# A change to a kernel

A Trainium2 kernel in Tile for eight cores. Each change is traced through the code before it is run; then its result is given, and at the end why.

## The inputs

From the reference program:

~~~python
kernel_name = 'mk_vit_tower_d1_tok_img512_r4_fbbe28'
~~~

The reference program's inputs, by name, type and shape, before any split over the cores:

~~~text
x: bfloat16 [8, 1, 128, 128]
L0_tok_W1_w: bfloat16 [128, 256]
L0_tok_W1_b: bfloat16 [128]
L0_tok_W1_sw: bfloat16 [128, 256]
L0_tok_W1_sb: bfloat16 [128]
L0_tok_W2_w: bfloat16 [128, 256]
L0_tok_W2_b: bfloat16 [128]
L0_tok_W2_sw: bfloat16 [128, 256]
L0_tok_W2_sb: bfloat16 [128]
L0_tok_W3_w: bfloat16 [128, 128]
L0_tok_W3_b: bfloat16 [128]
L0_tok_eps_in1: bfloat16 [256]
L0_tok_eps_out1: bfloat16 [128]
L0_tok_eps_in2: bfloat16 [256]
L0_tok_eps_out2: bfloat16 [128]
L0_attn_Wqkv: bfloat16 [384, 128]
L0_attn_bqkv: bfloat16 [384]
L0_attn_Wproj: bfloat16 [128, 128]
L0_attn_bproj: bfloat16 [128]
L0_ffn_ln_g: bfloat16 [128]
L0_ffn_ln_b: bfloat16 [128]
L0_ffn_wg_group: bfloat16 [128, 4]
L0_ffn_wg_inner: bfloat16 [4, 128, 8]
L0_ffn_W1: bfloat16 [4, 8, 128, 512]
L0_ffn_b1: bfloat16 [4, 8, 512]
L0_ffn_W2: bfloat16 [4, 8, 512, 128]
L0_ffn_b2: bfloat16 [4, 8, 128]
L0_ffn_gln_g: bfloat16 [4, 128]
L0_ffn_gln_b: bfloat16 [4, 128]
~~~

## The kernel

This version passes the check below.

~~~python
import math
import ml_dtypes
import numpy as np
from concourse import bass, mybir
BF = mybir.dt.bfloat16
F32 = mybir.dt.float32
A = mybir.ActivationFunctionType
OP = mybir.AluOpType
AX = mybir.AxisListType
EPS = 1e-5
EPS2 = EPS * EPS / (1 + EPS)
def input_shard_spec():
    g = ("core_a", "core_b")
    return {
        "x": (("core_a", "core_b", "hbm"), None, None, None),
        "L0_ffn_W1": (g, "hbm", None, None),
        "L0_ffn_W2": (g, "hbm", None, None),
        "L0_ffn_b1": (g, "hbm", None),
        "L0_ffn_b2": (g, "hbm", None),
    }
def _hilo(a):
    hi = a.astype(ml_dtypes.bfloat16)
    lo = (a - hi.astype(np.float64)).astype(ml_dtypes.bfloat16)
    return hi, lo
def _consts():
    bf = ml_dtypes.bfloat16
    perm = np.zeros((128, 128))
    for i in range(64):
        perm[2 * i, 2 * i + 1] = -1.0
        perm[2 * i + 1, 2 * i] = 1.0
    pos = np.arange(64, dtype=np.float64)[:, None]
    div = np.exp(np.arange(0, 128, 2, dtype=np.float64) * (-math.log(10000.0) / 128))
    pe = np.stack([np.sin(pos * div), np.cos(pos * div)], -1).reshape(64, 128)
    h1, l1 = _hilo((pe - pe.mean(1, keepdims=True)).T)
    h2, l2 = _hilo(pe)
    c1 = np.concatenate([perm.T.astype(bf), h1, l1, np.concatenate([h2, l2], 0)], 1).astype(bf)
    fr = 1.0 / 10000.0 ** (np.arange(0, 16, 2, dtype=np.float64) / 16)
    th = np.outer(np.arange(64, dtype=np.float64), fr)
    idx = (np.arange(128) % 16) // 2
    m0 = np.arange(128) % 32 < 16
    cf = np.zeros((128, 132), np.float32)
    cf[:, 0:64] = np.cos(th)[:, idx].T
    cf[:, 64:128] = np.sin(th)[:, idx].T
    cf[:, 128] = 0.25 * m0
    cf[:, 129] = 0.25 * ~m0
    cf[:, 130] = np.where(m0, math.log(0.25), -200.0)
    cf[:, 131] = np.where(m0, -200.0, math.log(0.25))
    return c1, cf
def kernel(tc, ins, outs):
    nc = tc.nc
    T, V, S, G, SP = nc.tensor, nc.vector, nc.scalar, nc.gpsimd, nc.sync
    out = outs[0]
    c1_d, cf_d = [nc.inline_tensor(a, name=n) for a, n in zip(_consts(), ("c1", "cf"))]
    i_ = lambda n: ins["L0_" + n]
    col = lambda d: d.rearrange("(c p) -> p c", p=128)
    with (
        tc.manual_schedule(),
        tc.sbuf_pool(name="sb", bufs=1) as pool,
        tc.psum_pool(name="ps", bufs=1) as pp,
    ):
        def sb(shape, dt, name):
            return pool.tile(shape, dt, name=name)
        def mm(o, l, r, start=True, stop=True, **k):
            return T.matmul(o, l, r, start=start, stop=stop, **k)
        bc = lambda ap, n: ap.to_broadcast([128, n])
        zall = sb([128, 8, 64], BF, "zall")
        wall = nc.dram_tensor("wall", [32, 8, 64], BF)
        recs = [sb([128, 8, 64], BF, f"rec{e}") for e in range(4)]
        every = sb([64, 8, 128], BF, "every")
        hct_ = pp.tile([128, 512], F32, name="hct")
        res_ = pp.tile([128, 512], F32, name="res")
        hct, res = hct_[:, 0:64], res_[0:64, 0:128]
        def bank(pl, name, tag, bufs):
            return pl.tile([128, 512], F32, name=name, tag=tag, bufs=bufs)
        xt = sb([8, 8, 256], BF, "xt")
        cc1 = sb([128, 640], BF, "cc1")
        cen, eye = cc1[:, 0:128], cc1[:, 128:256]
        cf = sb([128, 132], F32, "cf")
        w1 = sb([128, 256], BF, "w1")
        w2 = sb([128, 256], BF, "w2")
        sw1 = sb([128, 256], BF, "sw1")
        sw2 = sb([128, 256], BF, "sw2")
        eps = sb([128, 6], BF, "eps")
        bb = sb([128, 2], BF, "bb")
        sbb = sb([128, 2], BF, "sbb")
        w3 = sb([128, 128], BF, "w3")
        wqkv = sb([128, 3, 128], BF, "wqkv")
        wproj = sb([128, 128], BF, "wproj")
        bcols = sb([128, 5], BF, "bcols")
        wgi = sb([128, 4, 8], BF, "wgi")
        wgg = sb([128, 4], BF, "wgg")
        lng = sb([128, 2], BF, "lng")
        glng = sb([128, 4], BF, "glng")
        glnb = sb([40, 128], BF, "glnb")
        fw1 = sb([128, 4, 512], BF, "fw1")
        fw2 = sb([128, 4, 4, 128], BF, "fw2")
        fb1 = sb([128, 4, 4], BF, "fb1")
        fb2 = sb([128, 4], BF, "fb2")
        S.preload_act_table_set("natural_log_exp_and_others")
        onesb = sb([128, 128], BF, "onesb")
        V.memset(onesb[:], 1.0)
        G.dma_start(out=eps[:, 2:4], in_=col(i_("tok_eps_in2")))
        G.affine_select(
            out=eye, in_=onesb[:], pattern=[[-1, 128]], compare_op=OP.is_equal, fill=0.0, base=0, channel_multiplier=1
        )
        for k in range(2):
            G.dma_start(out=sbb[:, k : k + 1], in_=col(i_(f"tok_W{k + 1}_sb")))
            G.dma_start(out=bb[:, k : k + 1], in_=col(i_(f"tok_W{k + 1}_b")))
        G.dma_start(out=cc1[:, 256:640], in_=c1_d[:, :])
        G.dma_start(out=bcols[:, 1:4], in_=col(i_("attn_bqkv")))
        G.dma_start(out=bcols[:, 0:1], in_=col(i_("tok_W3_b")))
        ld = lambda o, i: SP.dma_start(out=o, in_=i)
        ld(eps[:, 4:5], col(i_("tok_eps_out1")))
        ld(eps[:, 5:6], col(i_("tok_eps_out2")))
        ld(eps[:, 0:2], col(i_("tok_eps_in1")))
        ld(xt[:].rearrange("b a (r c) -> b (a r) c", c=16), ins["x"][0, 0].rearrange("h (b c) -> b h c", c=16))
        ld(w1[:], i_("tok_W1_w")[:, :])
        ld(sw1[:], i_("tok_W1_sw")[:, :])
        ld(w2[:], i_("tok_W2_w")[:, :])
        ld(sw2[:], i_("tok_W2_sw")[:, :])
        ld(w3[:], i_("tok_W3_w")[:, :])
        ld(wqkv[:], i_("attn_Wqkv").rearrange("(t p) c -> p t c", p=128))
        ld(cf[:], cf_d[:, :])
        ld(wproj[:], i_("attn_Wproj")[:, :])
        ld(bcols[:, 4:5], col(i_("attn_bproj")))
        ld(lng[:, 0:1], col(i_("ffn_ln_g")))
        ld(lng[:, 1:2], col(i_("ffn_ln_b")))
        ld(wgi[:], i_("ffn_wg_inner").rearrange("g d e -> d g e"))
        ld(wgg[:], i_("ffn_wg_group")[:, :])
        ld(fw1[:], i_("ffn_W1").rearrange("a b d h -> d (a b) h"))
        ld(fb1[:], i_("ffn_b1").rearrange("a b (p c) -> p (a b) c", c=4))
        ld(fw2[:], i_("ffn_W2").rearrange("a b (p c) d -> p (a b) c d", c=4))
        ld(fb2[:], i_("ffn_b2").rearrange("a b d -> d (a b)"))
        ld(glng[:], i_("ffn_gln_g").rearrange("g d -> d g"))
        V.memset(glnb[:], 0.0)
        ld(glnb[32:36, :], i_("ffn_gln_b")[:, :])
        pid = SP.partition_id()
        epsc = sb([128, 3], F32, "epsc")
        V.memset(epsc[:, 0:1], EPS)
        V.memset(epsc[:, 1:2], EPS2)
        V.memset(epsc[:, 2:3], 2.0**-60)
        epsr = sb([1, 2], F32, "epsr")
        V.memset(epsr[:, 0:1], EPS2)
        V.memset(epsr[:, 1:2], EPS)
        onef = sb([1, 64], F32, "onef")
        V.memset(onef[:], 1.0)
        onesn = sb([128, 64], BF, "onesn")
        V.memset(onesn[:], -1.0)
        onesd = sb([128, 128], BF, "onesd")
        V.memset(onesd[:], 1.0 / 128)
        browb = sb([64, 40], F32, "browb")
        V.memset(browb[:], 0.0)
        V.memset(browb[:, 36:40], -1e30)
        gwall = sb([128, 40], F32, "gwall")
        V.memset(gwall[:], 0.0)
        vblk = sb([128, 640], BF, "vblk")
        oblk = sb([128, 640], BF, "oblk")
        V.memset(vblk[:], 0.0)
        V.memset(oblk[:], 0.0)
        def blk(tl, s2):
            v = tl[s2 * 64 : s2 * 64 + 64, :].rearrange("p (a x) -> p a x", x=320)[:, :, s2 * 32 : s2 * 32 + 288]
            return v.rearrange("p a (t y) -> p a t y", y=144)[:, :, :, 0:16]
        for s2 in range(2):
            V.memset(blk(oblk, s2), 1.0)
        V.tensor_scalar(out=cen, in0=eye, scalar1=-1.0 / 128, scalar2=None, op0=OP.add)
        eye2 = sb([128, 64], BF, "eye2")
        V.tensor_tensor(out=eye2[:], in0=eye[:, 0:64], in1=eye[:, 64:128], op=OP.add)
        eyef = sb([128, 128], F32, "eyef")
        V.tensor_copy(eyef[:], eye)
        dms = []
        def dm(n):
            for _ in range(n):
                mm(res_[:, 128:256], eye, eye, start=not dms, skip_group_check=True)
                dms.append(1)
        pxy_cm = tc.psum_pool(name="pxy", bufs=1)
        pxy = pxy_cm.__enter__()
        xb = lambda n: bank(pxy, n, "x", 1)
        yb = lambda n: bank(pxy, n, "y", 1)
        pa_cm = tc.psum_pool(name="pa", bufs=1)
        pa = pa_cm.__enter__()
        dm(19)
        ab = sb([128, 6], F32, "ab")
        fe = sb([128, 6], F32, "fe")
        V.scalar_tensor_tensor(out=ab[:], in0=eps[:], scalar=-1.0, in1=eps[:], op0=OP.mult, op1=OP.max)
        S.activation(ab[:], ab[:], A.Ln, bias=epsc[:, 2:3])
        S.activation(ab[:], ab[:], A.Exp, scale=-0.5)
        S.preload_act_table_set("mish")
        px_ = xb("px")
        px = px_[:, 0:128].rearrange("p (c t) -> p c t", c=2)
        for c in range(2):
            for k in range(8):
                mm(px[:, c, k * 8 : k * 8 + 8], xt[:, k, c * 128 : (c + 1) * 128], eye[:8, :8])
        xT = sb([128, 2, 64], BF, "xT")
        V.tensor_tensor(out=fe[:], in0=ab[:], in1=eps[:], op=OP.mult)
        deo = sb([128, 2, 128], BF, "deo")
        for j in range(2):
            V.tensor_scalar(out=deo[:, j, :], in0=eye, scalar1=fe[:, 4 + j : 5 + j], scalar2=None, op0=OP.mult)
        V.tensor_copy(xT[:], px)
        wT = sb([128, 2, 2, 2, 128], BF, "wT")
        def tr(n, m, rh):
            d = bank(pa, n, "w", 4)[:, 0:256].rearrange("p (c h) -> p c h", c=2)
            for c in range(2):
                mm(d[:, c, :], m[:, c * 128 : (c + 1) * 128], rh)
            return d
        def scaled(o, d, j):
            V.tensor_tensor(
                out=o, in0=d, in1=fe[:, 2 * j : 2 * j + 2].unsqueeze(2).to_broadcast([128, 2, 128]), op=OP.mult
            )
        d0 = tr("pw0", w1, eye)
        V.tensor_copy(wT[:, 0, 0], d0)
        dm(2)
        d1 = tr("psw0", sw1, deo[:, 0, :])
        dm(2)
        d2 = tr("pw1", w2, eye)
        bn = sb([128, 2], F32, "bn")
        scaled(wT[:, 0, 1], d1, 0)
        S.activation(wT[:, 1, 0], d2, A.Copy)
        d3 = tr("psw1", sw2, deo[:, 1, :])
        for j in range(2):
            V.scalar_tensor_tensor(
                out=bn[:, j : j + 1], in0=sbb[:, j : j + 1], scalar=fe[:, 4 + j : 5 + j], in1=bb[:, j : j + 1],
                op0=OP.mult, op1=OP.add,
            )
        scaled(wT[:, 1, 1], d3, 1)
        def linear(j, g_):
            for k in range(2):
                for c in range(2):
                    mm(g_, wT[:, j, k, c, :], xT[:, c, :], start=k + c == 0, stop=k + c == 2)
            return g_
        dm(2)
        pg0 = linear(0, yb("pg0")[:, 0:64])
        gate = sb([128, 64], F32, "gate")
        S.activation(gate[:], pg0, A.Mish, bias=bn[:, 0:1])
        S.preload_act_table_set("natural_log_exp_and_others")
        p3 = bank(pa, "p3", "w", 4)
        mm(p3[:, 0:256], w3[:], cc1[:, 0:256])
        pg1 = linear(1, xb("pg1")[:, 0:64])
        w3T = sb([128, 2, 128], BF, "w3T")
        V.tensor_copy(w3T[:].rearrange("p a b -> p (a b)"), p3[:, 0:256])
        wqT = sb([128, 5, 128], BF, "wqT")
        mm(hct, eye, cc1[:, 384:448], stop=False)
        mm(hct, eye, cc1[:, 448:512], start=False, stop=False)
        pq = [bank(pa, f"pq{t}", "w", 4) for t in range(2)]
        mm(pq[0][:, 0:256], wqkv[:, 0, :], cc1[:, 128:384])
        mm(pq[1][:, 0:256], wqkv[:, 1, :], cc1[:, 128:384])
        mm(hct, cen, bc(bcols[:, 0:1], 64), start=False, stop=False)
        xi = sb([128, 64], BF, "xi")
        V.scalar_tensor_tensor(out=xi[:], in0=pg1, scalar=bn[:, 1:2], in1=gate[:], op0=OP.add, op1=OP.mult)
        mm(hct, w3T[:, 0, :], xi[:], start=False)
        V.tensor_copy(wqT[:, 0:2, :].rearrange("p a b -> p (a b)"), pq[0][:, 0:256])
        pb = bank(pa, "pb", "w", 4)[:, 0:4].rearrange("p (a b) -> p a b", a=2)
        for ty in range(2):
            mm(pb[:, ty, :], cc1[:, 128 + ty * 128 : 256 + ty * 128], bcols[:, 1:3])
        hs = sb([128, 64], BF, "hs")
        V.tensor_copy(hs[:], hct)
        S.activation(wqT[:, 2:4, :].rearrange("p a b -> p (a b)"), pq[1][:, 0:256], A.Copy)
        sq = sb([128, 64], BF, "sq")
        V.tensor_tensor(out=sq[:], in0=hs[:], in1=hs[:], op=OP.mult)
        pbm = sb([128, 3, 2], F32, "pbm")
        V.tensor_tensor(
            out=pbm[:, 0:2, :], in0=pb[:, :, 0].unsqueeze(1).to_broadcast([128, 2, 2]),
            in1=cf[:, 128:130].unsqueeze(2).to_broadcast([128, 2, 2]), op=OP.mult,
        )
        V.tensor_copy(pbm[:, 2, :], pb[:, :, 1])
        rbq = sb([128, 2, 64], BF, "rbq")
        rbt = sb([128, 2, 2, 64], F32, "rbt")
        G.tensor_tensor(
            out=rbt[:], in0=cf[:, 0:128].rearrange("p (k c) -> p k c", k=2).unsqueeze(1).to_broadcast([128, 2, 2, 64]),
            in1=pbm[:, 0:2, :].unsqueeze(3).to_broadcast([128, 2, 2, 64]), op=OP.mult,
        )
        G.tensor_tensor(out=rbq[:], in0=rbt[:, :, 0, :], in1=rbt[:, :, 1, :], op=OP.add)
        pa_cm.__exit__(None, None, None)
        pb_cm = tc.psum_pool(name="pb", bufs=1, reuse_waits="tile")
        pbp = pb_cm.__enter__()
        PS = pbp.tile([128, 4, 512], F32, name="PS")
        pv = xb("pv")[:, 0:64]
        mm(pv, onesd[:], sq[:])
        pqk_ = yb("pqk")
        pqk = pqk_[:, 0:256].rearrange("p (a b t) -> p a b t", a=2, b=2)
        for qk in range(2):
            for ty in range(2):
                mm(pqk[:, ty, qk, :], wqT[:, 2 * qk + ty, :], hs[:])
        dm(4)
        lnv = sb([128, 64], F32, "lnv")
        rsm = sb([128, 3, 64], F32, "rsm")
        S.activation(lnv[:], pv, A.Ln, bias=epsc[:, 0:1])
        S.activation(rsm[:, 2, :], lnv[:], A.Exp, scale=-0.5)
        for t in range(2):
            S.activation(rsm[:, t, :], lnv[:], A.Exp, scale=-0.5, bias=cf[:, 130 + t : 131 + t])
        rt = sb([128, 2, 2, 64], F32, "rt")
        cs = cf[:, 0:128].rearrange("p (a b) -> p a b", a=2)
        V.tensor_tensor(out=rt[:], in0=pqk, in1=cs.unsqueeze(2).to_broadcast([128, 2, 2, 64]), op=OP.mult)
        rbk0 = sb([128, 64], F32, "rbk0")
        rbk = sb([128, 64], F32, "rbk")
        V.tensor_scalar(out=rbk0[:], in0=cf[:, 0:64], scalar1=pbm[:, 2, 0:1], scalar2=None, op0=OP.mult)
        rot = sb([128, 2, 64], F32, "rot")
        V.tensor_tensor(out=rot[:], in0=rt[:, 0], in1=rt[:, 1], op=OP.add)
        V.scalar_tensor_tensor(
            out=rbk[:], in0=cf[:, 64:128], scalar=pbm[:, 2, 1:2], in1=rbk0[:], op0=OP.mult, op1=OP.add
        )
        km = sb([128, 64], F32, "km")
        kr = sb([128, 64], BF, "kr")
        qm = sb([128, 2, 64], BF, "qm")
        V.tensor_tensor(out=km[:], in0=rot[:, 1, :], in1=rsm[:, 2, :], op=OP.mult)
        V.tensor_tensor(
            out=qm[:], in0=rot[:, 0, :].unsqueeze(1).to_broadcast([128, 2, 64]), in1=rsm[:, 0:2, :], op=OP.mult
        )
        V.tensor_tensor(out=kr[:], in0=km[:], in1=rbk[:], op=OP.add)
        qmf = qm[:].rearrange("p a b -> p (a b)")
        rbqf = rbq[:].rearrange("p a b -> p (a b)")
        dm(8)
        pn = lambda s: PS[:, s, 0:64]
        pt = lambda s: PS[(s % 2) * 64 : (s % 2) * 64 + 64, s // 2, 128:256]
        rows = lambda s: slice(32 * s, 32 * s + 32)
        for s in range(4):
            mm(pn(s), qmf[rows(s), :], kr[rows(s), :], stop=False, tile_position=(32 * s, 0))
        for s in range(4):
            mm(pn(s), rbqf[rows(s), :], kr[rows(s), :], start=False, tile_position=(32 * s, 0))
        aT = sb([128, 2, 64], BF, "aT")
        V.tensor_tensor(
            out=aT[:], in0=hs[:].unsqueeze(1).to_broadcast([128, 2, 64]),
            in1=rsm[:, 2, :].unsqueeze(1).to_broadcast([128, 2, 64]), op=OP.mult,
        )
        pwv = xb("pwv")
        mm(pwv[:, 0:128], wqkv[:, 2, :], eye)
        pw = yb("pw")
        mm(pw[:, 0:256], wproj[:], cc1[:, 0:256])
        S.activation(wqT[:, 4, :], pwv[:, 0:128], A.Copy)
        wpT = sb([128, 2, 128], BF, "wpT")
        mx = sb([128, 4], F32, "mx")
        V.reduce_max(out=mx[:], in_=PS[:, :, 0:64], axis=AX.X)
        dm(3)
        for s in range(4):
            mm(pt(s), kr[rows(s), :], qmf[rows(s), :], stop=False, tile_position=(32 * s, 64 * (s % 2)))
        for s in range(4):
            mm(pt(s), kr[rows(s), :], rbqf[rows(s), :], start=False, stop=False, tile_position=(32 * s, 64 * (s % 2)))
        dmx = [sb([128, 128], BF, f"dmx{s}") for s in range(4)]
        for s in range(4):
            if s < 3:
                V.tensor_scalar(out=dmx[s][:], in0=eye, scalar1=mx[:, s : s + 1], scalar2=None, op0=OP.mult)
            else:
                S.activation(dmx[s][:], eye, A.Copy, scale=mx[:, s : s + 1])
        pvv = xb("pvv")
        mm(pvv[:, 0:128], aT[:].rearrange("p a b -> p (a b)"), wqT[:, 4, :])
        for s in range(4):
            mm(pt(s), onesn[:], dmx[s][:], start=False, tile_position=(0, 64 * (s % 2)))
        S.activation(wpT[:].rearrange("p a b -> p (a b)"), pw[:, 0:256], A.Copy)
        for s2 in range(2):
            src = pvv[s2 * 64 : s2 * 64 + 64, 0:128].rearrange("p (a x t d) -> p a x t d", a=2, x=2, t=2)[:, :, s2]
            V.tensor_copy(blk(vblk, s2), src)
        pT = sb([128, 2, 2, 64], BF, "pT")
        S.activation(pT[:].rearrange("p a t q -> p a (t q)"), PS[:, 0:2, 128:256], A.Exp)
        mm(hct, cen, bc(bcols[:, 4:5], 64), start=False, stop=False, skip_group_check=True)
        mm(hct, wpT[:, 0, :], bc(bcols[:, 3:4], 64), start=False, stop=False, skip_group_check=True)
        mm(res, eye2[:], cc1[:, 512:640], stop=False)
        for b in (0, 4):
            mm(res, bc(bcols[:, b : b + 1], 64), eye, start=False, stop=False)
        mm(res, bc(bcols[:, 3:4], 64), wpT[:, 1, :], start=False, stop=False)
        mm(res, xi[:], w3T[:, 1, :], start=False, stop=False)
        pz, po = xb("pz")[:, 0:64], yb("po")[:, 0:64]
        for o, bl in ((pz, oblk), (po, vblk)):
            for j in range(4):
                mm(o, bl[:, j * 128 : (j + 1) * 128], pT[:, j // 2, j % 2, :], start=j == 0, stop=j == 3)
        rz = sb([128, 64], F32, "rz")
        V.reciprocal(out=rz[:], in_=pz)
        oT = sb([128, 64], BF, "oT")
        V.tensor_tensor(out=oT[:], in0=po, in1=rz[:], op=OP.mult)
        mm(PS[0:64, 2, 0:32], bc(lng[:, 1:2], 64), wgi[:].rearrange("p a b -> p (a b)"))
        S.activation(browb[:, 0:32], PS[0:64, 2, 0:32], A.Copy)
        dm(13)
        mm(hct, wpT[:, 0, :], oT[:], start=False, skip_group_check=True)
        mm(res, oT[:], wpT[:, 1, :], start=False, stop=False)
        gsc = sb([128, 1], F32, "gsc")
        V.tensor_scalar(out=gsc[:], in0=lng[:, 0:1], scalar1=(1 + EPS) ** -0.5, scalar2=None, op0=OP.mult)
        V.tensor_copy(gwall[:, 32:36], wgg[:])
        V.tensor_scalar(
            out=gwall[:, 0:32], in0=wgi[:].rearrange("p a b -> p (a b)"), scalar1=gsc[:], scalar2=None, op0=OP.mult
        )
        pb_cm.__exit__(None, None, None)
        pxy_cm.__exit__(None, None, None)
        pc_cm = tc.psum_pool(name="pc", bufs=1, reuse_waits="tile")
        pc = pc_cm.__enter__()
        hbank = lambda n: bank(pc, n, "h", 3)
        ybank = lambda n: bank(pc, n, "y", 3)
        sq2 = sb([128, 64], BF, "sq2")
        S.activation(sq2[:], hct, A.Square)
        hs2 = sb([128, 64], F32, "hs2")
        V.tensor_copy(hs2[:], hct)
        pv2 = ybank("pv2")[:, 0:64]
        pvn = ybank("pvn")[0:64, 0:2]
        mm(pvn, onef[:], epsr[:], stop=False)
        dm(2)
        mm(pv2, onesd[:], sq2[:])
        mm(pvn, sq2[:], onesd[:, 0:2], start=False)
        r2 = sb([128, 64], F32, "r2")
        rn = sb([64, 2], F32, "rn")
        S.activation(r2[:], pv2, A.Ln, bias=epsc[:, 1:2])
        S.activation(r2[:], r2[:], A.Exp, scale=-0.5)
        S.activation(rn[:], pvn, A.Ln)
        S.activation(rn[:], rn[:], A.Exp, scale=-0.5)
        plr = ybank("plr")[0:64, 0:40]
        mm(plr, hs2[:], gwall[:])
        pfr = hbank("pfr")[0:64, 0:128]
        mm(pfr, hs2[:], eyef[:])
        zT = sb([128, 64], BF, "zT")
        V.scalar_tensor_tensor(out=zT[:], in0=hs2[:], scalar=gsc[:], in1=r2[:], op0=OP.mult, op1=OP.mult)
        fr = sb([64, 128], BF, "fr")
        S.activation(fr[:], pfr, A.Copy, scale=rn[:, 1:2])
        G.tensor_copy(sb([128, 2], F32, "fence0")[:], bcols[:, 1:3])
        with tc.collective(
            replica_groups=[list(range(8))],
            shared_outs=[zall[:], wall[:, :, :], every[:]] + [r[:] for r in recs],
            sems=7,
        ) as cc:
            dg = sb([128, 4, 128], BF, "dg")
            G.tensor_tensor(
                out=dg[:], in0=eye.unsqueeze(1).to_broadcast([128, 4, 128]),
                in1=glng[:].unsqueeze(2).to_broadcast([128, 4, 128]), op=OP.mult,
            )
            inc = cc.remote_dma_broadcast_einops(zall[:], zT[:], remote_sem=cc.sems[0], repeat="R p f -> S p R f")
            cc.wait_inc(cc.sems[0], inc, acquire=[zall[:]])
            lg = sb([64, 5, 8], F32, "lg")
            lgf = lg[:].rearrange("p a b -> p (a b)")
            V.scalar_tensor_tensor(
                out=lgf[:, 0:32], in0=plr[:, 0:32], scalar=rn[:, 0:1], in1=browb[:, 0:32], op0=OP.mult, op1=OP.add
            )
            V.scalar_tensor_tensor(
                out=lgf[:, 32:40], in0=plr[:, 32:40], scalar=rn[:, 1:2], in1=browb[:, 32:40], op0=OP.mult, op1=OP.add
            )
            pb1 = hbank("pb1")[:, 0:16]
            w1v = fw1[:].rearrange("p e (h c) -> p e c h", c=4)
            for e in range(4):
                for c in range(4):
                    mm(pb1[:, e * 4 + c : e * 4 + c + 1], w1v[:, e, c, :], lng[:, 1:2])
            pcg = hbank("pcg")
            mm(pcg[:], cen, dg[:].rearrange("p g d -> p (g d)"))
            mm(res, eye[0:64, 0:64], fr[:], start=False, stop=False)
            dm(10)
            m8 = sb([64, 5, 8], F32, "m8")
            for i in range(5):
                V.max(out=m8[:, i, :], in_=lg[:, i, :])
            dl = sb([64, 45], F32, "dl")
            V.tensor_tensor(
                out=dl[:, 0:40].rearrange("p (a b) -> p a b", a=5), in0=lg[:], in1=m8[:, :, 0:1].to_broadcast([64, 5, 8]),
                op=OP.subtract,
            )
            V.tensor_tensor(out=dl[:, 40:45], in0=m8[:, :, 1], in1=m8[:, :, 0], op=OP.subtract)
            ex = sb([64, 45], F32, "ex")
            S.activation(ex[:], dl[:], A.Exp)
            mk = sb([64, 5, 8], F32, "mk")
            V.tensor_tensor(out=mk[:], in0=lg[:], in1=m8[:, :, 1:2].to_broadcast([64, 5, 8]), op=OP.is_ge)
            fb2f = sb([128, 4], F32, "fb2f")
            V.tensor_copy(fb2f[:], fb2[:])
            fb1f = sb([128, 4, 4], F32, "fb1f")
            V.tensor_tensor(out=fb1f[:], in0=pb1.rearrange("p (e c) -> p e c", e=4), in1=fb1[:], op=OP.add)
            cg = sb([128, 512], BF, "cg")
            S.activation(cg[:], pcg[:], A.Copy)
            sm = sb([64, 5], F32, "sm")
            V.tensor_scalar(out=sm[:], in0=ex[:, 40:45], scalar1=1.0, scalar2=None, op0=OP.add)
            V.tensor_tensor(out=mk[:], in0=ex[:, 0:40].rearrange("p (a b) -> p a b", a=5), in1=mk[:], op=OP.mult)
            V.reciprocal(out=sm[:], in_=sm[:])
            wt = sb([64, 5, 8], BF, "wt")
            V.tensor_tensor(out=wt[:], in0=mk[:], in1=sm[:].unsqueeze(2).to_broadcast([64, 5, 8]), op=OP.mult)
            gwn = sb([64, 4], F32, "gwn")
            V.tensor_tensor(out=gwn[:], in0=mk[:, 4, 0:4], in1=sm[:, 4:5].to_broadcast([64, 4]), op=OP.mult)
            zf = zall[:].rearrange("p a b -> p (a b)")
            iwb = sb([128, 4, 512], BF, "iwb")
            hb = [[sb([128, 512], BF, f"h{e}_{c}") for c in range(4)] for e in range(4)]
            ys = {}
            nh = [0]
            def hnext(n):
                nh[0] += 1
                return hct_[:] if nh[0] % 4 == 0 else hbank(n)[:]
            def up(e, c, on_act):
                ph = hnext(f"ph{e}{c}")
                mm(ph, w1v[:, e, c, :], zf)
                if on_act:
                    S.activation(hb[e][c][:], ph, A.Relu, bias=fb1f[:, e, c : c + 1])
                else:
                    V.tensor_scalar(
                        out=hb[e][c][:], in0=ph, scalar1=fb1f[:, e, c : c + 1], scalar2=0.0, op0=OP.add, op1=OP.max
                    )
            def down(e):
                if e < 3:
                    ys[e] = [(ybank(f"py{e}")[:], 0, 512)]
                else:
                    ys[e] = [(ybank("py3a")[:, 0:256], 0, 256), (hct_[:, 0:256], 256, 512)]
                for y, lo, hi in ys[e]:
                    for c in range(4):
                        mm(y, fw2[:, e, c, :], hb[e][c][:, lo:hi], start=c == 0, stop=c == 3)
            def send(e):
                se = sb([128, 8, 64], BF, f"se{e}")
                for y, lo, hi in ys[e]:
                    V.scalar_tensor_tensor(
                        out=se[:].rearrange("p a b -> p (a b)")[:, lo:hi], in0=y, scalar=fb2f[:, e : e + 1],
                        in1=iwb[:, e, lo:hi], op0=OP.add, op1=OP.mult,
                    )
                inc = cc.remote_dma_broadcast_einops(
                    recs[e][:], se[:], remote_sem=cc.sems[2 + e], rearrange="R p S f -> S p R f"
                )
                cc.wait_inc(cc.sems[2 + e], inc, acquire=[recs[e][:]])
            up(0, 0, True)
            up(0, 1, True)
            up(0, 2, True)
            pwt = ybank("pwt")[0:40, 0:64]
            mm(pwt, wt[:].rearrange("p a b -> p (a b)"), eye[:64, :64])
            wtT = sb([40, 64], BF, "wtT")
            V.tensor_copy(wtT[:], pwt)
            inc = cc.remote_dma_broadcast_einops(
                wall[:, :, :], wtT[0:32, :], remote_sem=cc.sems[1], repeat="R p f -> S p R f"
            )
            cc.wait_inc(cc.sems[1], inc, acquire=[wall[:, :, :]])
            for e in range(4):
                SP.dma_start(
                    out=iwb[:, e, :],
                    in_=wall[bass.ds(pid * 4 + e, 1), :, :].rearrange("e r t -> e (r t)").to_broadcast([128, 512]),
                )
            up(0, 3, False)
            up(1, 0, True)
            up(1, 1, False)
            up(1, 2, True)
            up(1, 3, False)
            down(0)
            up(2, 0, True)
            up(2, 1, False)
            up(2, 2, True)
            up(2, 3, True)
            down(1)
            send(0)
            up(3, 0, True)
            up(3, 1, True)
            up(3, 2, False)
            up(3, 3, True)
            down(2)
            send(1)
            send(2)
            down(3)
            send(3)
            py = hbank("pyc")[:, 0:256].rearrange("p (g t) -> p g t", g=4)
            pn_ = hbank("pnat")
            mm(py, cen, zT[:].unsqueeze(1).to_broadcast([128, 4, 64]), stop=False)
            mm(py, cen, bc(lng[:, 1:2], 256), start=False, stop=False)
            mm(pn_[0:64, :], zT[:], cg[:], stop=False)
            mm(pn_[0:64, :], bc(lng[:, 1:2], 64), cg[:], start=False)
            mm(res, wtT[:], glnb[:], start=False, stop=False)
            for e in range(4):
                for h in range(2):
                    mm(py, cen, recs[e][:, h::2, :], start=False, stop=e == 3 and h == 1)
                for j in range(8):
                    g = j // 2
                    mm(
                        pn_[0:64, g * 128 : g * 128 + 128], recs[e][:, j, :], cg[:, g * 128 : g * 128 + 128],
                        start=False, skip_group_check=True,
                    )
            sq3 = sb([128, 4, 64], BF, "sq3")
            S.activation(sq3[:], py, A.Square)
            nb = sb([64, 4, 128], BF, "nb")
            V.tensor_copy(nb[:].rearrange("p g d -> p (g d)"), pn_[0:64, :])
            pv3 = hbank("pv3")[0:64, 0:4]
            for g in range(4):
                mm(pv3[:, g : g + 1], sq3[:, g, :], onesd[:, 0:1])
            r3 = sb([64, 4], F32, "r3")
            S.activation(r3[:], pv3, A.Ln, bias=epsc[0:64, 0:1])
            S.activation(r3[:], r3[:], A.Exp, scale=-0.5)
            dr = [sb([64, 64], BF, f"dr{g}") for g in range(4)]
            for g in range(4):
                V.tensor_scalar(
                    out=dr[g][:], in0=eye[0:64, 0:64], scalar1=r3[:, g : g + 1], scalar2=gwn[:, g : g + 1],
                    op0=OP.mult, op1=OP.mult,
                )
                mm(res, dr[g][:], nb[:, g, :], start=False, stop=g == 3)
            fin = sb([64, 128], BF, "fin")
            V.tensor_copy(fin[:], res)
            inc = cc.remote_dma_broadcast_einops(every[:], fin[:], remote_sem=cc.sems[6], repeat="R p f -> S p R f")
            cc.wait_inc(cc.sems[6], inc, acquire=[every[:]])
            for h in range(2):
                SP.dma_start(out=out[4 * h : 4 * h + 4].rearrange("b t d -> t b d"), in_=every[:, 4 * h : 4 * h + 4, :])
        pc_cm.__exit__(None, None, None)
~~~

## The check

Each version is built for the chip and then run in the instruction-level simulator with its race detector on. The run must end, and the outputs must be finite and agree with the reference within bounds. A version can fail by a data race, a semaphore race, a deadlock, NaN or inf, wrong values, a read of memory that it has not written, or a refusal by the build. The simulator fills memory that was never written with NaN and refuses most reads of bytes that still belong to an earlier tile. Tile gives a tile its slot at its first write; tiles of one tag take their slots in the order in which the code first writes them, while other ready work may be reordered; a deadlock over slots is found when the kernel is built.

## Change 1, to the kernel above

~~~diff
--- before.py
+++ after.py
@@ -412,11 +412,6 @@
             shared_outs=[zall[:], wall[:, :, :], every[:]] + [r[:] for r in recs],
             sems=7,
         ) as cc:
-            dg = sb([128, 4, 128], BF, "dg")
-            G.tensor_tensor(
-                out=dg[:], in0=eye.unsqueeze(1).to_broadcast([128, 4, 128]),
-                in1=glng[:].unsqueeze(2).to_broadcast([128, 4, 128]), op=OP.mult,
-            )
             inc = cc.remote_dma_broadcast_einops(zall[:], zT[:], remote_sem=cc.sems[0], repeat="R p f -> S p R f")
             cc.wait_inc(cc.sems[0], inc, acquire=[zall[:]])
             lg = sb([64, 5, 8], F32, "lg")
@@ -432,8 +427,6 @@
             for e in range(4):
                 for c in range(4):
                     mm(pb1[:, e * 4 + c : e * 4 + c + 1], w1v[:, e, c, :], lng[:, 1:2])
-            pcg = hbank("pcg")
-            mm(pcg[:], cen, dg[:].rearrange("p g d -> p (g d)"))
             mm(res, eye[0:64, 0:64], fr[:], start=False, stop=False)
             dm(10)
             m8 = sb([64, 5, 8], F32, "m8")
@@ -451,18 +444,16 @@
             V.tensor_tensor(out=mk[:], in0=lg[:], in1=m8[:, :, 1:2].to_broadcast([64, 5, 8]), op=OP.is_ge)
             fb2f = sb([128, 4], F32, "fb2f")
             V.tensor_copy(fb2f[:], fb2[:])
+            glngf = sb([128, 4], F32, "glngf")
+            V.tensor_copy(glngf[:], glng[:])
             fb1f = sb([128, 4, 4], F32, "fb1f")
             V.tensor_tensor(out=fb1f[:], in0=pb1.rearrange("p (e c) -> p e c", e=4), in1=fb1[:], op=OP.add)
-            cg = sb([128, 512], BF, "cg")
-            S.activation(cg[:], pcg[:], A.Copy)
             sm = sb([64, 5], F32, "sm")
             V.tensor_scalar(out=sm[:], in0=ex[:, 40:45], scalar1=1.0, scalar2=None, op0=OP.add)
             V.tensor_tensor(out=mk[:], in0=ex[:, 0:40].rearrange("p (a b) -> p a b", a=5), in1=mk[:], op=OP.mult)
             V.reciprocal(out=sm[:], in_=sm[:])
             wt = sb([64, 5, 8], BF, "wt")
             V.tensor_tensor(out=wt[:], in0=mk[:], in1=sm[:].unsqueeze(2).to_broadcast([64, 5, 8]), op=OP.mult)
-            gwn = sb([64, 4], F32, "gwn")
-            V.tensor_tensor(out=gwn[:], in0=mk[:, 4, 0:4], in1=sm[:, 4:5].to_broadcast([64, 4]), op=OP.mult)
             zf = zall[:].rearrange("p a b -> p (a b)")
             iwb = sb([128, 4, 512], BF, "iwb")
             hb = [[sb([128, 512], BF, f"h{e}_{c}") for c in range(4)] for e in range(4)]
@@ -536,39 +527,33 @@
             send(2)
             down(3)
             send(3)
+            pgb = hbank("pgb")[:, 0:256].rearrange("p (g t) -> p g t", g=4)
+            gwb = sb([128, 4, 64], F32, "gwb")
+            for g in range(4):
+                mm(pgb[:, g, :], eye[0:40, 32 + g : 33 + g].to_broadcast([40, 128]), wtT[:])
+            for g in range(4):
+                S.activation(gwb[:, g, :], pgb[:, g, :], A.Copy, scale=glngf[:, g : g + 1])
+            send(3)
             py = hbank("pyc")[:, 0:256].rearrange("p (g t) -> p g t", g=4)
-            pn_ = hbank("pnat")
             mm(py, cen, zT[:].unsqueeze(1).to_broadcast([128, 4, 64]), stop=False)
             mm(py, cen, bc(lng[:, 1:2], 256), start=False, stop=False)
-            mm(pn_[0:64, :], zT[:], cg[:], stop=False)
-            mm(pn_[0:64, :], bc(lng[:, 1:2], 64), cg[:], start=False)
-            mm(res, wtT[:], glnb[:], start=False, stop=False)
             for e in range(4):
                 for h in range(2):
                     mm(py, cen, recs[e][:, h::2, :], start=False, stop=e == 3 and h == 1)
-                for j in range(8):
-                    g = j // 2
-                    mm(
-                        pn_[0:64, g * 128 : g * 128 + 128], recs[e][:, j, :], cg[:, g * 128 : g * 128 + 128],
-                        start=False, skip_group_check=True,
-                    )
             sq3 = sb([128, 4, 64], BF, "sq3")
             S.activation(sq3[:], py, A.Square)
-            nb = sb([64, 4, 128], BF, "nb")
-            V.tensor_copy(nb[:].rearrange("p g d -> p (g d)"), pn_[0:64, :])
-            pv3 = hbank("pv3")[0:64, 0:4]
+            yg = sb([128, 4, 64], F32, "yg")
+            V.tensor_tensor(out=yg[:], in0=py, in1=gwb[:], op=OP.mult)
+            pv3 = hbank("pv3")[:, 0:256].rearrange("p (g t) -> p g t", g=4)
+            mm(res, wtT[:], glnb[:], start=False, stop=False)
+            mm(pv3, onesd[:], sq3[:])
+            r3 = sb([128, 4, 64], F32, "r3")
+            S.activation(r3[:], pv3, A.Ln, bias=epsc[:, 0:1])
+            S.activation(r3[:], r3[:], A.Exp, scale=-0.5)
+            tg = sb([128, 4, 64], BF, "tg")
+            V.tensor_tensor(out=tg[:], in0=yg[:], in1=r3[:], op=OP.mult)
             for g in range(4):
-                mm(pv3[:, g : g + 1], sq3[:, g, :], onesd[:, 0:1])
-            r3 = sb([64, 4], F32, "r3")
-            S.activation(r3[:], pv3, A.Ln, bias=epsc[0:64, 0:1])
-            S.activation(r3[:], r3[:], A.Exp, scale=-0.5)
-            dr = [sb([64, 64], BF, f"dr{g}") for g in range(4)]
-            for g in range(4):
-                V.tensor_scalar(
-                    out=dr[g][:], in0=eye[0:64, 0:64], scalar1=r3[:, g : g + 1], scalar2=gwn[:, g : g + 1],
-                    op0=OP.mult, op1=OP.mult,
-                )
-                mm(res, dr[g][:], nb[:, g, :], start=False, stop=g == 3)
+                mm(res, tg[:, g, :], eye, start=False, stop=g == 3)
             fin = sb([64, 128], BF, "fin")
             V.tensor_copy(fin[:], res)
             inc = cc.remote_dma_broadcast_einops(every[:], fin[:], remote_sem=cc.sems[6], repeat="R p f -> S p R f")
~~~

### Trace

1. The hunks in order.
 - Hunk 1 removes `dg` and its GpSimd multiply.
 - Hunk 2 removes the `pcg` tile (tag "h") and its matmul.
 - Hunk 3 adds `glngf` [128,4] F32 and removes `cg` and `gwn`.
 - Hunk 4, after the kept `send(3)`, adds `pgb` (tag "h"), `gwb`, eight instructions on them, and a further `send(3)`. That call touches `se3`, `recs[3]` and `cc.sems[5]`.
 - Hunk 4 also removes `pn_`, `nb`, `dr` and the token-major matmuls. It adds `yg`, a [128,4,64] `pv3` and `r3`, `tg`, and four matmuls into `res`.

2. Removed names. `dg`, `pcg`, `cg`, `gwn`, `pn_`, `nb` and `dr` have no reader left in the changed text. `glng` is now read only by `V.tensor_copy(glngf[:], glng[:])`, after its load. No wait disappears apart from those that Tile would have generated for the removed accesses. `mk` still feeds `wt`.

3. Is `pgb` legal and right? The stationary operand is `eye[0:40, 32 + g : 33 + g].to_broadcast([40, 128])` and the moving one is `wtT[:]`, [40,64]. So K=40, M=128, N=64, with both operands bf16 from partition 0. For g=0 the column selects row 32 of `wtT`; for g=3 it selects row 35. Columns 32 to 39 of `wt` are the group row `[:, 4, :]`, so rows 32 to 35 hold the four group weights that `gwn` held, now rounded to bf16. All 40 rows of `wtT` are written by `V.tensor_copy(wtT[:], pwt)`. The rounding is of the same size as that already applied to the inner weights.

4. Does each of the four matmuls, with start true, wipe its neighbours in the bank? The Trainium skill's PSUM page says that `first_mm` clears bits over the 2 KiB bank, not data. Columns g*64 to g*64+63 are disjoint and none is accumulated onto later, so all four results survive. ScalarE then writes `gwb[:, g, :]` with a [128,1] scale, the form already used for `fr`.

5. Slots of tag "h": `pgb`, `pyc` and `pv3` are first written in that order with three buffers. The preceding `ph` tiles are released by the Relu reads. `pgb` is freed by the four copies, which need only `glngf` and `pgb`. Dropping `pcg` and `pnat` reduces pressure, and no cycle appears here.

6. New normalisation. `py` is [128 d, 4 g, 64 t], centred by `cen`. `sq3` is its square, and `mm(pv3, onesd[:], sq3[:])` gives the mean over d, replicated on all 128 partitions, with 256 columns in one bank. `r3 = exp(-0.5*ln(var+EPS))`, using `epsc[:, 0:1]` on 128 partitions. `yg = py*gwb` has one PSUM input, and `tg = yg*r3`. `mm(res, tg[:, g, :], eye)` has lhsT [128,64] and rhs [128,128], giving [64,128] as `res` requires. Bias through `glnb` stays, once, before the g loop, and `stop=g == 3` closes the group. The arithmetic equals the old formula.

7. Space: the removed 1 KiB tiles `dg`, `cg` and `nb` roughly balance `gwb`, `yg`, `r3` and `tg`; growth is about 1 KiB per partition at most.

8. Now the second `send(3)`. Its local reads: `ys[3]` is `(ybank("py3a")[:, 0:256], 0, 256), (hct_[:, 0:256], 256, 512)`. Is `py3a` still alive? No tag "y" tile is first written after it, so its slot is not taken. `hct_` is last written by `down(3)`; no `up` follows. `iwb[:, 3, :]` and `fb2f` are unchanged. The second `se3` thus gets the same values as the first.

9. The `se3` slot: `sb` passes only a name in a pool of one buffer, so the second `se3` shares the first one's slot if the tag follows the name. Its write must wait until the first broadcast has read the slot, which does not depend on the second call. That gives ordering rather than a cycle. Whether the builder objects to a repeated name is not shown.

10. The semaphore. Every other semaphore in the block has one broadcast and one wait: sems 0, 1, 2, 3, 4 and 6. `sems=7` gives exactly one per exchange. With the change, index 2+3=5 carries two broadcasts from each of eight cores and two `cc.wait_inc(cc.sems[2 + e], inc, acquire=[recs[e][:]])` on each core.

11. Is core B's first wait protected from core A's second increment? Let each core's first broadcast contribute one share to B's sem 5; the first wait needs eight shares. The best ordering on A: its second broadcast names `recs[3]` after A's own first wait, so suppose it issues only after A received all eight first shares. That proves core C's data reached A, but nothing about C's write to B. The Trainium skill's DMA page says that nothing orders DMAs across the 16 engines, and only a completed full increment proves landing. So B can hold seven first shares plus A's second share, and its first wait is met while C's share is outstanding. The same page warns that two DMAs in flight sharing one semaphore can pass a wait early.

12. Does any line close this? Between the two sends stand only the `pgb` matmuls and `gwb` copies, all local to a core. No message from B to A says that B's first wait has passed. The increment of A's second broadcast is therefore unordered with B's first wait. Had the wait consumed or cleared the count, the unordered early share would be as harmful.

13. Does this become a data race on `recs[3]`? Its readers, `recs[e][:, h::2, :]`, follow the second wait in the code, and a cumulative second wait needs all sixteen shares. Both writes from one source carry equal values, and A's second source tile follows the completion of A's first broadcast. So the reads probably stay ordered and the values right; the fault sits on the semaphore itself.

14. Weighing. The new normalisation and group gate hold in shape, layout and value. The repeated `send(3)` reuses `cc.sems[5]`, so one wait can be met by increments of either round, on every core. The race detector should report this whatever the timing, since no ordering exists. A refusal over a repeated `se3`, or a data race on `recs[3]`, is less likely. The forecast is a semaphore race.

Verdict before the run: it fails with a semaphore race (chance of passing: 6 in 100).

### Result

The version failed with a data race.

~~~text
concourse.bass_interp.WorkerRaceCondition: Worker process crashed during simulation: 1 (exit code 1), 2 (exit code 1), 3 (exit code 1), 4 (exit code 1), 5 (exit code 1), 6 (exit code 1), 7 (exit code 1), 8 (exit code 1)
Worker 1 raised bass_rust.RaceCondition: Multi-core race on rec3_106: prior op issued by core 5, current op issued by core 5 (detected on core 0)
WRITE(rec3_106) without proper synchronization with prior op WRITE(rec3_106) that updates collective_5_88 to 8, but this WRITE only waited on collective_5_88 >= 0.
Prior Instruction I-661 :  PL RemoteDMABroadcastHostgenTriggerAnt wait:S[DVE_88]>=86 out=[dt.bfloat16@rec3_106_set:[[512, 128], [1, 512]]] in=[dt.bfloat16@se3_658_set:[[512, 128], [1, 512]]] contiguous_bytes=128 remote_sem=106 remote_sem_name=collective_5_88 local_sem_update=SyncUpdate(sync_type='semaphore', id=130, ant_name='DMAHOSTGEN2_88', update_mode='sem-add-imm', update_value=16, update_reg=None) src_stride_d=128 src_stride_i=262144 src_stride_j=0 dst_stride_s=128 dst_stride_i=262144 dst_stride_j=0 dim_i=128 dim_j=1 dst_shared=False cce=0 cce_dtype=0 replica_group_size=8 port_peer_only=F [cut]
Current Instruction I-676 :  PL RemoteDMABroadcastHostgenTriggerAnt wait:S[DVE_88]>=88 out=[dt.bfloat16@rec3_106_set:[[512, 128], [1, 512]]] in=[dt.bfloat16@se3_673_set:[[512, 128], [1, 512]]] contiguous_bytes=128 remote_sem=106 remote_sem_name=collective_5_88 local_sem_update=SyncUpdate(sync_type='semaphore', id=131, ant_name='DMAHOSTGEN3_88', update_mode='sem-add-imm', update_value=16, update_reg=None) src_stride_d=128 src_stride_i=262144 src_stride_j=0 dst_stride_s=128 dst_stride_i=262144 dst_stride_j=0 dim_i=128 dim_j=1 dst_shared=False cce=0 cce_dtype=0 replica_group_size=8 port_peer_only [cut]
Prior Instruction Traceback:
File "kernel.py", line 529, in kernel
send(3)
File "kernel.py", line 489, in send
inc = cc.remote_dma_broadcast_einops(
~~~

## Trying a fix

The message names two WRITEs of `rec3_106`, both issued by core 5 and detected on core 0. I-661 comes from the first `send(3)`; I-676, with source `se3_673`, is likely the further `send(3)` after the `gwb` copies. The prior write brings `collective_5_88` to 8; the current one waited only for 0 of it. Its printed wait, `DVE_88` at 88, concerns core 5's Vector engine. `cc.wait_inc` executes nothing by default, and core 5's own count would not prove landing on core 0. Step 10 saw the reused semaphore, but step 13 left the two writes unordered. The added call set this off. A repair must leave one write per sender into `recs[3]`. Dropping the added call does so and keeps the earlier dispatch; the other sends run once.

~~~diff
--- before.py
+++ after.py
@@ -534,5 +534,4 @@
             for g in range(4):
                 S.activation(gwb[:, g, :], pgb[:, g, :], A.Copy, scale=glngf[:, g : g + 1])
-            send(3)
             py = hbank("pyc")[:, 0:256].rearrange("p (g t) -> p g t", g=4)
             mm(py, cen, zT[:].unsqueeze(1).to_broadcast([128, 4, 64]), stop=False)
~~~

With one `send(3)`, each core pushes once into every `recs[3]`, and `cc.sems[5]` gains 2 from each of eight senders, 16 in all, for one announced count. The payload and its readers stay. The new normalisation and `pgb` now run unmasked: rounding of the group weights to bf16 or the broadcast stationary column could still fail. Shapes and order hold on reading, so these risks weigh little. Chance of passing: 90 in 100.

The patched version passed the check.

The run confirms that with one `send(3)` the race is gone and the new normalisation and `pgb` pass the check; the patched version was not run on a chip. It cures the fault and gives up only the duplicate push. The traceback of I-676 is left out, but only the two `send(3)` calls write `recs[3]` and the printed traceback of I-661 names the first, so I-676 is the further call. "A repair must leave one write per sender" is too strong: holding each sender's second push until its first has landed on every receiver would also order the writes.

## Why change 1 failed

The deciding rule is from the tools' source: the wait declared by `cc.wait_inc` is for the arrivals on this core, so it does not prove that this core's push has landed in the peers' copies. Before the change, each sender wrote each `recs[e]` once, so no second write needed ordering.

On a chip only the checker objects: both pushes carry the same values, since `ys[3]`, `iwb` and `fb2f` do not change between them, and the readers of `recs[3]` follow both announced counts (not run).

The trace in hindsight. Steps 8 to 10 found the right line, but step 11 applied its "nothing about C's write to B" to the semaphore alone, not to A's own two writes. No local read of `recs[3]` stands between the two sends; the readers come after both announcements. The check reported the two writes, not the semaphore race of steps 11, 12 and 14.

Step 13 asked only about readers and leaned on "Both writes from one source carry equal values". Equal values keep the result right but do not order a write against a write. So its conclusion that "the fault sits on the semaphore itself" and step 14's ranking of a data race on `recs[3]` as less likely were false. Its "A's second source tile follows the completion of A's first broadcast" was assumed from a shared slot; a freed source would still not show that the data had landed on every receiver. `recs[e][:]` as destination of both calls showed the pair before the run. Step 9's doubt about the repeated name is settled: the build accepted it and got as far as the simulation. The patched version also bears out steps 3 to 6 on the new arithmetic, within the check's bounds.

To carry over. When a change repeats a remote broadcast into one receive buffer, check what makes each sender's second push wait until its first has landed on every receiver; a default `wait_inc` declares this core's own count, which does not prove landing on the peers, and equal values do not satisfy the race detector.
